# A change to a kernel

A Trainium2 kernel in raw Bass. Each change is traced through the code before it is run; then its result is given, and at the end why.

## The inputs

From the reference program:

~~~python
kernel_name = 'mk_conv_seq_d2_conv_nchw256_r2_a24d8c'
~~~

The reference program's inputs, by name, type and shape:

~~~text
x: float32 [8, 128, 32, 32]
L0_conv_theta_w: float32 [128, 128]
L0_conv_theta_b: float32 [128]
L0_conv_phi_w: float32 [128, 128]
L0_conv_phi_b: float32 [128]
L0_conv_g_w: float32 [128, 128]
L0_conv_g_b: float32 [128]
L0_conv_wz_w: float32 [128, 128]
L0_conv_wz_b: float32 [128]
L0_conv_w: float32 []
L1_conv_Wq: float32 [16, 128]
L1_conv_bq: float32 [16]
L1_conv_Wk: float32 [16, 128]
L1_conv_bk: float32 [16]
L1_conv_Wv: float32 [128, 128]
L1_conv_bv: float32 [128]
L1_conv_gamma: float32 []
L1_conv_Wf: float32 [128, 256]
L1_conv_bf: float32 [128]
~~~

## The kernel

This version passes the check below. Parts that the changes do not touch are left out, as marked.

~~~python
from contextlib import ExitStack
import concourse.bass as bass
from concourse import mybir
B, C, N, CK = 8, 128, 1024, 16
P = 128
HALF = N // 2
TPB = HALF // P
KT = N // P
CPB = 4
ROW = 32
KROWS = 3 * ROW
BLOCKS = []
for _i in range(B + 2):
    if _i < B:
        BLOCKS.append((0, _i, 0))
    _between = [(1, _i - 2, 1)] if 0 <= _i - 2 else []
    _second = [(0, _i, 1)] if _i < B else []
    BLOCKS += _second + _between if _i == B - 1 else _between + _second
    if 0 <= _i - 1 < B:
        BLOCKS.append((1, _i - 1, 0))
UNITS = TPB * len(BLOCKS)
PERIOD = 16
LOOP_FROM, LOOP_TRIPS = 20, 5
LOOP_TO = LOOP_FROM + PERIOD * LOOP_TRIPS
LAST_STEP = UNITS + 5
def block_index(layer, b, h):
    return BLOCKS.index((layer, b, h))
def _schedule():
    at = {k: ([], []) for k in range(LAST_STEP)}
    def put(k, when, *groups):
        at[k][when].extend(groups)
# ... lines 32 to 39 left out
    put(9, 1, ("g", 1, 1))
    put(10, 0, ("z", 0, 0))
    put(10, 1, ("g", 1, 2))
    put(11, 0, ("setup", 0, 0))
    put(11, 1, ("g", 1, 3))
    put(12, 0, ("y", 0, 1))
    put(12, 1, ("k", 0, 0))
    put(13, 1, ("z", 0, 1))
    put(14, 1, ("q", 0, 0))
    put(15, 0, ("f", 0, 0))
    put(15, 1, ("k", 0, 1))
    put(16, 0, ("theta", 2, 0))
    put(16, 1, ("theta", 2, 1))
    put(17, 0, ("phi", 2, 0))
    put(17, 1, ("v", 0, 0))
    put(18, 0, ("phi", 2, 1))
    put(18, 1, ("v", 0, 1))
    put(19, 0, ("v", 0, 2))
    put(19, 1, ("v", 0, 3), ("q", 0, 1))
    for i in range(2, B):
        k = LOOP_FROM + PERIOD * (i - 2)
        put(k, 0, ("y", i - 1, 0))
        put(k, 1, ("f", i - 2, 1))
        put(k + 1, 1, ("z", i - 1, 0))
        put(k + 2, 0, ("g", i, 0))
        put(k + 2, 1, ("y", i - 1, 1))
        put(k + 3, 0, ("g", i, 1))
        put(k + 3, 1, ("g", i, 2))
        put(k + 4, 0, ("g", i, 3))
        put(k + 4, 1, ("z", i - 1, 1))
        put(k + 5, 0, ("r", i - 2, 0))
        if i == B - 1:
            continue
        put(k + 6, 1, ("q", i - 1, 0))
        put(k + 7, 1, ("k", i - 1, 0))
        put(k + 8, 0, ("f", i - 1, 0))
        put(k + 8, 1, ("k", i - 1, 1))
        put(k + 9, 1, ("q", i - 1, 1))
        put(k + 10, 1, ("r", i - 2, 1))
        put(k + 11, 1, ("theta", i + 1, 0))
        put(k + 12, 0, ("theta", i + 1, 1))
        put(k + 13, 0, ("phi", i + 1, 0))
        put(k + 14, 0, ("phi", i + 1, 1))
        for n in range(4):
            put(k + 12 + n, 1, ("v", i - 1, n))
    t = LOOP_FROM + PERIOD * (B - 3)
    put(t + 7, 1, ("q", B - 2, 0))
    put(t + 8, 0, ("f", B - 2, 0))
    put(t + 8, 1, ("k", B - 2, 0))
    put(t + 9, 1, ("k", B - 2, 1))
    put(t + 10, 0, ("y", B - 1, 0))
    put(t + 11, 0, ("z", B - 1, 0))
    for n in range(4):
        put(t + 10 + n, 1, ("v", B - 2, n))
    put(t + 12, 0, ("f", B - 2, 1))
    put(t + 14, 0, ("y", B - 1, 1))
    put(t + 14, 1, ("q", B - 2, 1))
    put(t + 15, 0, ("r", B - 3, 1))
    put(t + 15, 1, ("k", B - 1, 0))
    put(t + 16, 0, ("z", B - 1, 1))
    put(t + 16, 1, ("q", B - 1, 0))
    put(t + 17, 0, ("f", B - 1, 0))
    put(t + 17, 1, ("k", B - 1, 1))
    for n in range(4):
        put(t + 18 + n, 1, ("v", B - 1, n))
    put(t + 19, 1, ("r", B - 2, 0))
    put(t + 20, 0, ("f", B - 1, 1))
    put(t + 22, 1, ("q", B - 1, 1))
    put(t + 23, 1, ("r", B - 2, 1))
    put(t + 27, 1, ("r", B - 1, 0))
    put(t + 30, 1, ("r", B - 1, 1))
    return at
SCHEDULE = _schedule()
ORDER = {}
for _k in range(LAST_STEP):
    for _g in SCHEDULE[_k][0] + SCHEDULE[_k][1]:
        ORDER[_g] = len(ORDER)
LOOP_GROUPS = sum(len(SCHEDULE[k][0] + SCHEDULE[k][1]) for k in range(LOOP_FROM))
GROUPS_PER_PERIOD = sum(len(SCHEDULE[k][0] + SCHEDULE[k][1]) for k in range(LOOP_FROM, LOOP_FROM + PERIOD))
HURRIED = {0: (6, 6, 7, 7), 1: (10, 10, 11, 11), 30: (126, 126, 127, 127), 31: (128, 128, 130, 131)}
VALUE_STEPS = [HURRIED.get(gb, tuple(TPB * gb + 6 + c for c in range(CPB))) for gb in range(len(BLOCKS))]
SPLIT_X = {3: 1, 14: 2, **{LOOP_FROM + PERIOD * (i - 2) + 9: i + 1 for i in range(2, B - 1)}}
KEEP_X = {0: 0, 5: 1, **{LOOP_FROM + PERIOD * (i - 2) + 5: i for i in range(2, B)}}
LOAD_X = {0: 1, 6: 2, **{LOOP_FROM + PERIOD * (i - 2) + 7: i + 1 for i in range(2, B - 1)}}
WARM_UP = 9
W_THETA, W_PHI, W_G, W_Z, W_F2, W_F1, W_V, W_Q = range(0, 8 * P, P)
W_K = W_Q + CK
W_COLS = 7 * P + 2 * CK
SPLIT_COLS = 5 * P
def build(nc, x, weights_t, columns, qk_bias, g_bias, gates, out):
    f32, f32r = mybir.dt.float32, mybir.dt.float32r
    ALU, ACT, AX = mybir.AluOpType, mybir.ActivationFunctionType, mybir.AxisListType
    with ExitStack() as ctx:
        def sb(name, shape, dt=f32):
            return ctx.enter_context(nc.sbuf_tensor(name, shape, dt))
        def sem(name):
            return ctx.enter_context(nc.semaphore(name))
        w_all = sb("w_all", [P, W_COLS])
        w_parts = sb("w_parts", [P, 2, SPLIT_COLS], f32r)
        w_hi, w_lo = w_parts[:, 0, :], w_parts[:, 1, :]
        wqk = sb("wqk", [P, 2, 3, ROW])
        wqk_hi = sb("wqk_hi", [P, 2, KROWS], f32r)
        wqk_lo = sb("wqk_lo", [P, 2, KROWS], f32r)
        wv = sb("wv", [P, P])
        wv_parts = sb("wv_parts", [P, 2, P], f32r)
        f_bias = sb("f_bias", [P, 1])
        g_bias_rows = sb("g_bias_rows", [P, P])
        col = sb("col", [P, 5])
        qk_b = sb("qk_b", [P, 2])
# ... lines 149 to 188 left out
        z_hi = sb("z_hi", [P, N], f32r)
        z_lo = sb("z_lo", [P, N], f32r)
# ... lines 191 to 194 left out
        def theta_of(b):
            return (v_hi, v_lo) if b == 0 else (theta_hi, theta_lo)
        def phi_of(b):
            return (z_hi, z_lo) if b == 0 else (phi_hi, phi_lo)
        def g_of(b):
            return (g_hi_0, g_lo_0) if b == 0 else (g_hi, g_lo)
        def q_of(b):
            return {B - 2: theta_lo, B - 1: theta_hi}.get(b, q_op)
        def k_of(b):
            return {B - 2: phi_lo, B - 1: phi_hi}.get(b, k_op)
        def v_of(b):
            return {B - 2: (x_hi, x_lo), B - 1: (g_hi, g_lo)}.get(b, (v_hi, v_lo))
        def f_of(b):
            return x_keep_0 if b == B - 2 else f_part
        scores = ctx.enter_context(nc.psum_tensor("scores", [P, 2, N], f32))
        trans = ctx.enter_context(nc.psum_tensor("trans", [P, N], f32))
        accum = ctx.enter_context(nc.psum_tensor("accum", [P, HALF], f32))
        misc = ctx.enter_context(nc.psum_tensor("misc", [P, HALF], f32))
# ... lines 213 to 217 left out
        consts_ready = sem("consts_ready")
# ... lines 219 to 221 left out
        wqk_made = sem("wqk_made")
        wqk_split = sem("wqk_split")
# ... lines 224 to 232 left out
        pt_lo_ready = sem("pt_lo_ready")
        pv_done = sem("pv_done")
        accum_drained = sem("accum_drained")
        r_inv_ready = sem("r_inv_ready")
        misc_ready = sem("misc_ready")
        misc_drained = sem("misc_drained")
        op_hi_ready = sem("op_hi_ready")
        proj_split = sem("proj_split")
        first_ready = sem("first_ready")
        first_hi = sem("first_hi")
        x_first = [sem("x_first_0"), sem("x_first_1")]
        x_first_hi = sem("x_first_hi")
        r_split = sem("r_split")
# ... lines 246 to 255 left out
        def units(k, it):
            return k + 1 + PERIOD * it
        def banks(k, bank, it):
            return 2 * k + bank + 1 + 2 * PERIOD * it
        def blocks(gb, it):
            return gb + 1 + (PERIOD // TPB) * it
        def chunks(gb, c, it):
            return CPB * gb + c + 1 + PERIOD * it
        def groups(group, it):
            n = ORDER[group]
            if not isinstance(it, int) and n < LOOP_GROUPS:
                kind, b, h = group
                n = max(n, ORDER[kind, b + 1, h] - GROUPS_PER_PERIOD)
            return n + 1 + GROUPS_PER_PERIOD * it
        def halves(b, h, it, each=1):
            return each * (2 * b + h + 1) + 2 * each * it
        def ops(kind, b, h, it):
            before = [g for g in ORDER if g[0] in ("q", "k") and ORDER[g] <= ORDER[(kind, b, h)]]
            return len(before) + 4 * it
        def projection(kind, b, h, it):
            return 8 * b + 4 * (kind == "phi") + 2 * h + 2 + 8 * it
        def out_count(gb, it):
            return sum(1 for n in range(gb + 1) if BLOCKS[n][0] == 1) + 2 * it
        def cols(h):
            return slice(h * HALF, (h + 1) * HALF)
        def f(ap):
            return ap.bitcast(f32)
        def steps(engine, emit):
            for k in range(LOOP_FROM):
                emit(k, 0)
            with engine.Fori(0, LOOP_TRIPS) as it:
                for k in range(LOOP_FROM, LOOP_FROM + PERIOD):
                    emit(k, it)
            for k in range(LOOP_TO, LAST_STEP):
                emit(k, 0)
        def slot(gb):
            layer, _, h = BLOCKS[gb]
            return 2 * layer + h
        def last_of_slot(gb):
            layer, b, h = BLOCKS[gb]
            return block_index(layer, b - 1, h) if b else gb - PERIOD // TPB
        def drained_block(k):
            ended = [gb for gb in range(len(BLOCKS)) if VALUE_STEPS[gb][-1] == k - 1]
            return ended[0] if ended else None
        def quarter_free(engine, kind, b, h, it):
            if kind == "g" and b == 1:
                engine.wait_ge(g_split, halves(0, h, it, 2))
            elif kind == "g" and b > 1:
                engine.wait_ge(v_split, halves(b - 2, h, it, 2))
            elif kind == "v" and b < B - 1:
                engine.wait_ge(g_split, halves(b + 1, h, it, 2))
            elif kind == "v":
                engine.wait_ge(v_split, halves(b - 1, h, it, 2))
        def value_quarter(quarter):
            full = values_full[:, :].rearrange("p (q n c) -> p q n c", q=4, n=2)
            main, cross = (misc[:, :].rearrange("p (n s c) -> p n s c", n=2, s=2)[:, :, s, :] for s in (0, 1))
            return full[:, quarter, :, :], main, cross
        def summed_block(k):
            gb, off = divmod(k - 5, TPB)
            return gb if off == 0 and 0 <= gb < len(BLOCKS) else None
        block = ctx.enter_context(nc.Block())
        @block.sync
        def _(sp):
            for h in range(2):
                sp.dma_start(x_raw[:, cols(h)], x[0, :, cols(h)]).then_inc(x_first[h], 16)
            sp.dma_start(col[:, :], columns).then_inc(small_loaded, 16)
            sp.dma_start(qk_b[:, :], qk_bias).then_inc(small_loaded, 16)
            sp.dma_start(gate[:, :], gates.partition_broadcast(P)).then_inc(small_loaded, 16)
            sp.dma_start(g_bias_rows[:, :], g_bias.partition_broadcast(P)).then_inc(small_loaded, 16)
            sp.dma_start(w_all[:, 2 * P:W_COLS], weights_t[:, 2 * P:W_COLS]).then_inc(rest_loaded, 16)
            def emit(k, it):
                if k in LOAD_X:
                    b = LOAD_X[k]
                    sp.wait_ge(x_kept, b + it)
                    sp.dma_start(x_raw[:, :], x[b + it]).then_inc(x_loaded, 16)
                gb = drained_block(k)
                if gb is not None and BLOCKS[gb][0] == 1:
                    _, b, h = BLOCKS[gb]
                    sp.wait_ge(out_ready, out_count(gb, it))
                    sp.dma_start(out[b + it, :, cols(h)], o_sb[:, cols(h)]).then_inc(stored[h], 16)
            steps(sp, emit)
            for h in range(2):
                sp.wait_ge(stored[h], 16 * B)
        @block.tensor
        def _(pe):
            def three(dst, hi_l, lo_l, hi_r, lo_r):
                nc.tensor.matmul(dst, hi_l, hi_r, start=True, stop=False)
                nc.tensor.matmul(dst, hi_l, lo_r, start=False, stop=False)
                return nc.tensor.matmul(dst, lo_l, hi_r, start=False, stop=True)
            def unit_scores(k, it):
                layer, b, h = BLOCKS[k // TPB]
                t = k % TPB
                if k >= 2:
                    pe.wait_ge(probs_ready, units(k - 2, it))
                if k == 0:
                    pe.wait_ge(proj_split, 6)
                elif t == 0 and layer == 0:
                    pe.wait_ge(proj_split, projection("phi", b, 1, it))
                if t == 0 and layer == 1:
                    ops = [("q", b, h)] + [("k", b, 0), ("k", b, 1)]
                    pe.wait_ge(misc_drained, groups(max(ops, key=ORDER.get), it))
                for half in range(2):
                    if k == 0 and half == 1:
                        pe.wait_ge(proj_split, 8)
                    dst = scores[:, k % 2, cols(half)]
                    if layer == 0:
                        queries = slice(TPB * h + t, N, KT)
                        (t_hi, t_lo), (p_hi, p_lo) = theta_of(b), phi_of(b)
                        last = three(dst, t_hi[:, queries], t_lo[:, queries], p_hi[:, cols(half)], p_lo[:, cols(half)])
                    else:
                        q0 = h * HALF + t * P
                        last = nc.tensor.matmul(dst, q_of(b)[0:KROWS, q0:q0 + P], k_of(b)[0:KROWS, cols(half)],
                                                start=True, stop=True)
                last.then_inc(scores_ready, 1)
            def unit_transposes(k, it):
                pe.wait_ge(probs_ready, units(k, it))
                for bank in range(2):
                    if k >= 1:
                        pe.wait_ge(pt_lo_ready, banks(k - 1, bank, it))
                    for n in range(4 * bank, 4 * bank + 4):
                        last = nc.tensor.transpose(trans[:, n * P:(n + 1) * P], probs[:, k % 2, n * P:(n + 1) * P],
                                                   ident[:, :])
                    last.then_inc(trans_ready, 1)
            def value_chunk(gb, c, it):
# ... lines 380 to 389 left out
                if last_block:
                    pair, part = divmod(c, 2)
                    if part == 0:
                        pe.wait_ge(pt_lo_ready, banks(TPB * gb + 2 * pair + 1, 1, it))
                    tiles, queries = range(4 * part, 4 * part + 4), slice(pair * 2 * P, (pair + 1) * 2 * P)
                dst = accum[:, queries]
                for n in tiles:
# ... lines 397 to 399 left out
                    nc.tensor.matmul(dst, hi[:, tile], p_lo, start=False, stop=False)
                    last = nc.tensor.matmul(dst, lo[:, tile], p_hi, start=False, stop=(n == KT - 1))
                last.then_inc(pv_done, 1)
            def small(group, it):
                kind, b, h = group
                if ORDER[group]:
                    pe.wait_ge(misc_drained, ORDER[group] + GROUPS_PER_PERIOD * it)
                if kind in ("theta", "phi"):
                    w0 = W_THETA if kind == "theta" else W_PHI
                    pe.wait_ge(x_split, 2 * (b + 1) + 2 * it)
                    last = three(misc[:, :], w_hi[:, w0:w0 + P], w_lo[:, w0:w0 + P], x_hi[:, cols(h)], x_lo[:, cols(h)])
                elif kind in ("g", "v"):
                    if kind == "g":
                        pe.wait_ge(x_split, 2 * (b + 1) + 2 * it)
                        m_hi, m_lo, w = x_hi, x_lo, w_parts[:, :, W_G:W_G + P]
                    else:
                        pe.wait_ge(z_split, halves(b, h // 2, it, 2))
                        m_hi, m_lo, w = z_hi, z_lo, wv_parts[:, :, :]
                    for n in range(2):
                        tile = slice((2 * h + n) * P, (2 * h + n + 1) * P)
                        c0 = 2 * n * P
                        nc.tensor.matmul(misc[:, c0:c0 + 2 * P], m_hi[:, tile], w, start=True, stop=False)
                        last = nc.tensor.matmul(misc[:, c0:c0 + P], m_lo[:, tile], w[:, 0, :], start=False, stop=True)
                elif kind == "y":
                    pe.wait_ge(accum_drained, blocks(block_index(0, b, h), it))
                    for n in range(4):
                        last = nc.tensor.transpose(misc[:, n * P:(n + 1) * P], ut[:, h, n * P:(n + 1) * P], ident[:, :])
                elif kind == "z":
                    pe.wait_ge(y_split, halves(b, h, it, 2))
                    last = three(misc[:, :], w_hi[:, W_Z:W_Z + P], w_lo[:, W_Z:W_Z + P], y_hi[:, :], y_lo[:, :])
                elif kind in ("q", "k"):
                    i = 0 if kind == "q" else 1
                    pe.wait_ge(z_split, halves(b, h, it, 2))
                    last = three(misc[0:KROWS, :], wqk_hi[:, i, :], wqk_lo[:, i, :], z_hi[:, cols(h)], z_lo[:, cols(h)])
                elif kind == "f":
                    last = three(misc[:, :], w_hi[:, W_F2:W_F2 + P], w_lo[:, W_F2:W_F2 + P],
                                 z_hi[:, cols(h)], z_lo[:, cols(h)])
                elif kind == "r":
                    pe.wait_ge(diag_ready, 2 * out_count(block_index(1, b, h), it))
                    nc.tensor.matmul(misc[:, :], ones_r[:, :], diag_hi[:, :], start=True, stop=False)
                    last = nc.tensor.matmul(misc[:, :], ones_r[:, :], diag_lo[:, :], start=False, stop=True)
                else:
                    pe.wait_ge(consts_ready, 3)
                    nc.tensor.matmul(misc[:, 0:P], w_all[:, W_V:W_V + P], w_all[:, W_F1:W_F1 + P], start=True, stop=True)
                    last = nc.tensor.matmul(misc[:, P:P + 1], w_all[:, W_F1:W_F1 + P], col[:, 3:4],
                                            start=True, stop=True)
                last.then_inc(misc_ready, 1)
            pe.wait_ge(consts_ready, 2)
            for _ in range(WARM_UP):
# ... lines 449 to 479 left out
        def _(act):
# ... lines 481 to 492 left out
            def unit_exp(k, it):
                gb, t = divmod(k, TPB)
                act.wait_ge(max_ready, units(k, it))
                if k >= 2:
                    act.wait_ge(trans_ready, banks(k - 2, 1, it))
                if t == 0 and gb >= 5:
                    act.wait_ge(r_inv_ready, blocks(last_of_slot(gb), it))
                nc.scalar.activation(probs[:, k % 2, :], scores[:, k % 2, :], ACT.Exp, bias=neg_max[:, k % 4:k % 4 + 1],
                                     accum_out=row_sum[:, slot(gb), t:t + 1]).then_inc(probs_ready, 1)
            def unit_hi(k, it):
                gb, t = divmod(k, TPB)
                for bank in range(2):
                    act.wait_ge(trans_ready, banks(k, bank, it))
                    if t == 0 and bank == 0 and gb >= 2:
                        act.wait_ge(pv_done, chunks(gb - 2, CPB - 1, it))
                    nc.scalar.activation(pt_hi[:, gb % 2, 4 * bank:4 * bank + 4, t * P:(t + 1) * P],
                                         trans[:, cols(bank)].rearrange("p (n q) -> p n q", n=4),
                                         ACT.Copy).then_inc(pt_hi_ready, 1)
            def small(group, it):
                kind, b, h = group
                if kind not in ("theta", "phi", "v", "q", "k", "f", "r"):
                    return
                act.wait_ge(misc_ready, groups(group, it))
                if kind == "v":
                    quarter, main, _ = value_quarter(h)
                    if h % 2 == 0:
                        quarter_free(act, kind, b, h // 2, it)
                    nc.scalar.activation(quarter, main, ACT.Copy).then_inc(v_copied, 1)
                    return
                if kind in ("theta", "phi"):
                    c = 0 if kind == "theta" else 1
                    if projection(kind, b, h, 0) > 4:
                        act.wait_ge(proj_split, projection(kind, b, h, it) - 4)
                    nc.scalar.activation(proj_full[:, h, :], misc[:, :], ACT.Identity,
                                         bias=col[:, c:c + 1]).then_inc(misc_drained, 1)
                elif kind in ("q", "k"):
                    dst, c = (q_of(b), 0) if kind == "q" else (k_of(b), 1)
                    nc.scalar.activation(dst[0:KROWS, cols(h)], misc[0:KROWS, :], ACT.Identity,
                                         bias=qk_b[0:KROWS, c:c + 1]).then_inc(op_hi_ready, 1)
                elif kind == "f":
                    if b > 0 and b != B - 2:
                        last = (1, b - 2 if b == B - 1 else b - 1, h)
                        act.wait_ge(out_ready, out_count(block_index(*last), it))
                    if (b, h) == (0, 0):
                        act.wait_ge(setup_done, 1)
                    nc.scalar.activation(f_of(b)[:, cols(h)], misc[:, :], ACT.Identity,
                                         bias=f_bias[:, :]).then_inc(misc_drained, 1)
                else:
                    nc.scalar.activation(r_rows[:, :], misc[:, :], ACT.Copy).then_inc(misc_drained, 1)
            def keep_x(b, it):
                act.wait_ge(x_split, 2 * b + 2 + 2 * it)
                if b >= 2:
                    act.wait_ge(misc_drained, groups(("z", b - 1, 1), it))
                dst = x_keep_0 if b == 0 else x_keep
                nc.scalar.activation(dst[:, :], x_raw[:, :], ACT.Identity, scale=keep[:, 0:1],
                                     bias=keep[:, 1:2]).then_inc(x_kept, 1)
            def emit(k, it):
                gb = drained_block(k)
                if gb is not None and BLOCKS[gb][0] == 0:
                    _, b, h = BLOCKS[gb]
                    act.wait_ge(pv_done, chunks(gb, CPB - 1, it))
                    if b > 0:
                        act.wait_ge(misc_ready, groups(("y", b - 1, h), it))
                    nc.scalar.activation(ut[:, h, :], accum[:, :], ACT.Copy).then_inc(accum_drained, 1)
                if 0 <= k - 2 < UNITS:
                    unit_hi(k - 2, it)
# ... lines 559 to 562 left out
                if k in KEEP_X:
                    if k == 0:
                        act.wait_ge(keep_made, 2)
                    keep_x(KEEP_X[k], it)
            steps(act, emit)
        @block.vector
        def _(dve):
            nc.vector.memset(ones[:, :], 1.0).then_inc(consts_ready, 1)
            nc.vector.memset(ones_r[:, :].bitcast(f32), 1.0).then_inc(consts_ready, 1)
            nc.vector.memset(wqk[:, :, :, :], 0.0).then_inc(wqk_made, 1)
            dve.wait_ge(weights_loaded, 16)
            nc.vector.tensor_copy(w_hi[:, 0:2 * P], w_all[:, 0:2 * P]).then_inc(w_split, 1)
            dve.wait_ge(w_split, 1)
            nc.vector.tensor_tensor(w_lo[:, 0:2 * P], w_all[:, 0:2 * P], f(w_hi[:, 0:2 * P]),
                                    ALU.subtract).then_inc(w_split, 1)
            for h in range(2):
                dve.wait_ge(x_first_hi, h + 1)
                nc.vector.tensor_tensor(x_lo[:, cols(h)], x_raw[:, cols(h)], f(x_hi[:, cols(h)]),
                                        ALU.subtract).then_inc(x_split, 1)
            dve.wait_ge(small_loaded, 64)
            for n, (h, i) in enumerate(((0, 0), (0, 1), (1, 0), (1, 1))):
                dve.wait_ge(first_hi, n + 1)
                hi, lo = theta_of(0) if i == 0 else phi_of(0)
                nc.vector.scalar_tensor_tensor(lo[:, cols(h)], scores[:, i, cols(h)], col[:, i:i + 1], f(hi[:, cols(h)]),
                                               ALU.add, ALU.subtract).then_inc(proj_split, 2)
            def late_setup():
                dve.wait_ge(rest_loaded, 16)
                dve.wait_ge(consts_ready, 2)
                nc.vector.tensor_scalar(qk_b[:, 0:1], qk_b[:, 0:1], CK ** -0.5, None, ALU.mult).then_inc(consts_ready, 1)
                dve.wait_ge(wqk_made, 1)
                for i, (w0, scale) in enumerate(((W_Q, CK ** -0.5), (W_K, 1.0))):
                    for n in range(3):
                        nc.vector.tensor_scalar(wqk[:, i, n, 0:CK], w_all[:, w0:w0 + CK], scale, None,
                                                ALU.mult).then_inc(wqk_made, 1)
                dve.wait_ge(wqk_made, 7)
                flat = wqk[:, :, :, :].rearrange("p i n c -> p i (n c)")
                nc.vector.tensor_copy(wqk_hi[:, :, :], flat).then_inc(wqk_split, 1)
                dve.wait_ge(wqk_split, 1)
                nc.vector.tensor_tensor(wqk_lo[:, :, :], flat, f(wqk_hi[:, :, :]), ALU.subtract).then_inc(wqk_split, 1)
            def unit_max(k, it):
                dve.wait_ge(scores_ready, units(k, it))
                if k >= 4:
                    dve.wait_ge(probs_ready, units(k - 4, it))
                nc.vector.tensor_reduce(neg_max[:, k % 4:k % 4 + 1], scores[:, k % 2, :], AX.X, ALU.max,
                                        negate=True).then_inc(max_ready, 1)
            def unit_lo(k, it):
                gb, t = divmod(k, TPB)
                for bank in range(2):
                    dve.wait_ge(pt_hi_ready, banks(k, bank, it))
                    if t == 0 and bank == 0 and gb >= 2:
                        dve.wait_ge(pv_done, chunks(gb - 2, CPB - 1, it))
                    at = (slice(None), gb % 2, slice(4 * bank, 4 * bank + 4), slice(t * P, (t + 1) * P))
                    nc.vector.tensor_tensor(pt_lo[at], trans[:, cols(bank)].rearrange("p (n q) -> p n q", n=4),
                                            f(pt_hi[at]), ALU.subtract).then_inc(pt_lo_ready, 1)
            def small(group, it):
                kind, b, h = group
                if kind in ("theta", "phi", "f", "r"):
                    return
                if kind in ("q", "k"):
                    dve.wait_ge(op_hi_ready, ops(kind, b, h, it))
                    dst, c, r0 = (q_of(b), 0, ROW) if kind == "q" else (k_of(b), 1, 2 * ROW)
                    rows = slice(r0, r0 + ROW)
                    nc.vector.scalar_tensor_tensor(dst[rows, cols(h)], misc[rows, :], qk_b[rows, c:c + 1],
                                                   f(dst[rows, cols(h)]), ALU.add,
                                                   ALU.subtract).then_inc(misc_drained, 1)
                    return
                dve.wait_ge(misc_ready, groups(group, it))
                four = misc[:, :].rearrange("p (n c) -> p n c", n=4)
                if kind in ("g", "v"):
                    quarter, main, cross = value_quarter(h)
                    if kind == "g":
                        if h % 2 == 0:
                            quarter_free(dve, kind, b, h // 2, it)
                        nc.vector.tensor_tensor(quarter, main, g_bias_rows[:, :].unsqueeze(1).broadcast_to([P, 2, P]),
                                                ALU.add).then_inc(g_biased, 1)
                        dve.wait_ge(g_biased, 4 * b + h + 1 + 4 * it)
                    else:
                        dve.wait_ge(v_copied, 4 * b + h + 1 + 4 * it)
                    nc.vector.tensor_tensor(quarter, cross, quarter, ALU.add).then_inc(misc_drained, 1)
                elif kind == "y":
                    if 2 * b + h:
                        dve.wait_ge(y_split, halves(b, h, it, 2) - 2)
                    gb = block_index(0, b, h)
                    dve.wait_ge(r_inv_ready, blocks(gb, it))
                    nc.vector.tensor_tensor(y_full[:, :].rearrange("p (n c) -> p n c", n=4), four,
                                            r_inv[:, slot(gb), :].unsqueeze(2).broadcast_to([P, 4, P]),
                                            ALU.mult).then_inc(misc_drained, 1)
                elif kind == "z":
                    if 2 * b + h:
                        dve.wait_ge(z_split, halves(b, h, it, 2) - 2)
                    dve.wait_ge(x_kept, b + 1 + it)
                    keep_of = x_keep_0 if b == 0 else x_keep
                    nc.vector.scalar_tensor_tensor(z_full[:, :], misc[:, :], gate[:, 0:1], keep_of[:, cols(h)],
                                                   ALU.mult, ALU.add).then_inc(misc_drained, 1)
                else:
                    nc.vector.scalar_tensor_tensor(f_bias[:, :], misc[:, P:P + 1], gate[:, 1:2], col[:, 4:5],
                                                   ALU.mult, ALU.add).then_inc(setup_done, 1)
                    nc.vector.tensor_scalar(wv[:, :], misc[:, 0:P], gate[:, 1:2], None,
                                            ALU.mult).then_inc(misc_drained, 1)
                    dve.wait_ge(misc_drained, groups(group, it))
                    nc.vector.tensor_copy(wv_parts[:, 0, :], wv[:, :]).then_inc(wv_split, 1)
                    dve.wait_ge(wv_split, 1)
                    nc.vector.tensor_tensor(wv_parts[:, 1, :], wv[:, :], f(wv_parts[:, 0, :]), ALU.subtract).then_inc(wv_split, 1)
            def emit(k, it):
                gb = drained_block(k)
                if gb is not None and BLOCKS[gb][0] == 1:
                    _, b, h = BLOCKS[gb]
                    dve.wait_ge(pv_done, chunks(gb, CPB - 1, it))
                    dve.wait_ge(misc_drained, groups(("r", b, h), it))
                    if b > 0:
                        dve.wait_ge(stored[h], 16 * b + 16 * it)
                    nc.vector.tensor_tensor(o_sb[:, cols(h)], accum[:, :], r_rows[:, :],
                                            ALU.mult).then_inc(accum_drained, 1)
                    dve.wait_ge(accum_drained, blocks(gb, it))
                    dve.wait_ge(misc_drained, groups(("f", b, h), it))
                    nc.vector.tensor_tensor(o_sb[:, cols(h)], o_sb[:, cols(h)], f_of(b)[:, cols(h)],
                                            ALU.add).then_inc(out_ready, 1)
                gb = summed_block(k)
                if gb is not None:
                    dve.wait_ge(probs_ready, units(TPB * gb + TPB - 1, it))
                    nc.vector.reciprocal(r_inv[:, slot(gb), :], row_sum[:, slot(gb), :]).then_inc(r_inv_ready, 1)
                if 0 <= k - 2 < UNITS:
                    unit_lo(k - 2, it)
# ... lines 686 to 696 left out
        def _(pool):
# ... lines 698 to 700 left out
            def round_to(hi, full):
                return nc.gpsimd.tensor_tensor(hi, full, zero[:, :].broadcast_to([P, full.shape[1]]), ALU.add)
            def split_x(b, it):
                pool.wait_ge(x_loaded, 16 * b + 16 * it)
                pool.wait_ge(misc_ready, groups(("g", b - 1, 3), it))
                round_to(x_hi[:, :], x_raw[:, :]).then_inc(x_split, 1)
                pool.wait_ge(x_split, 2 * b + 1 + 2 * it)
                nc.gpsimd.tensor_tensor(x_lo[:, :], x_raw[:, :], f(x_hi[:, :]), ALU.subtract).then_inc(x_split, 1)
            def parts(full, hi, lo, done, count):
                round_to(hi, full).then_inc(done, 1)
                pool.wait_ge(done, count - 1)
                nc.gpsimd.tensor_tensor(lo, full, f(hi), ALU.subtract).then_inc(done, 1)
            def small(group, it):
                kind, b, h = group
                if kind not in ("theta", "phi", "g", "v", "y", "z"):
                    return
                if kind in ("g", "v"):
                    if h % 2 == 0:
                        return
                    h = h // 2
                pool.wait_ge(misc_drained, groups(group, it))
                if kind in ("theta", "phi"):
                    hi, lo = (theta_hi, theta_lo) if kind == "theta" else (phi_hi, phi_lo)
                    parts(proj_full[:, h, :], hi[:, cols(h)], lo[:, cols(h)], proj_split, projection(kind, b, h, it))
                    return
                if kind == "g":
                    if b > 1:
                        pool.wait_ge(pv_done, chunks(block_index(0, b - 1, 1), CPB - 1, it))
                    hi, lo = g_of(b)
                    parts(values_full[:, cols(h)], hi[:, cols(h)], lo[:, cols(h)], g_split, halves(b, h, it, 2))
                elif kind == "v":
                    if b > 0 and b != B - 2:
                        last = (0, b, 1) if b == B - 1 else (1, b - 1, 1)
                        pool.wait_ge(pv_done, chunks(block_index(*last), CPB - 1, it))
                    hi, lo = v_of(b)
                    parts(values_full[:, cols(h)], hi[:, cols(h)], lo[:, cols(h)], v_split, halves(b, h, it, 2))
                elif kind == "y":
                    if 2 * b + h:
                        last = ("z", b, 0) if h else ("z", b - 1, 1)
                        pool.wait_ge(misc_ready, groups(last, it))
                    parts(y_full[:, :], y_hi[:, :], y_lo[:, :], y_split, halves(b, h, it, 2))
                else:
                    if b > 0:
                        readers = [(kind, b - 1, h) for kind in ("q", "k", "f")] + [("v", b - 1, 2 * h + 1)]
                        last = max(readers, key=ORDER.get)
                        pool.wait_ge(misc_ready, groups(last, it))
                    parts(z_full[:, :], z_hi[:, cols(h)], z_lo[:, cols(h)], z_split, halves(b, h, it, 2))
            def emit(k, it):
                if k in SPLIT_X:
                    split_x(SPLIT_X[k], it)
                gb = summed_block(k - 1)
                if gb is not None and BLOCKS[gb][0] == 1:
                    _, b, h = BLOCKS[gb]
                    n = out_count(gb, 0)
                    pool.wait_ge(r_inv_ready, blocks(gb, it))
                    if n > 1 or not isinstance(it, int):
                        last = ORDER["r", b, 0] if h else ORDER["r", b - 1, 1] if b else ORDER["r", b, 1] - GROUPS_PER_PERIOD
# ... lines 758 to 777 left out
            nc.gpsimd.tensor_scalar(keep[:, 0:1], gate[:, 0:1], -1.0, 1.0, ALU.mult, ALU.add).then_inc(keep_made, 1)
            nc.gpsimd.tensor_tensor(keep[:, 1:2], gate[:, 0:1], col[:, 2:3], ALU.mult).then_inc(keep_made, 1)
            steps(pool, emit)
def kernel(x, L0_conv_theta_w, L0_conv_theta_b, L0_conv_phi_w, L0_conv_phi_b, L0_conv_g_w, L0_conv_g_b,
# ... lines 782 to 784 left out
    import concourse.bacc as bacc
    from concourse.bass_utils import run_bass_kernel_spmd
    def a(v):
        return np.asarray(v)
    f1, f2 = a(L1_conv_Wf)[:, :C], a(L1_conv_Wf)[:, C:]
    qk = np.zeros((P, 2), np.float32)
    for n in range(3):
        qk[ROW * n:ROW * n + CK, 0] = a(L1_conv_bq)
        qk[ROW * n:ROW * n + CK, 1] = a(L1_conv_bk)
    arrays = {
        "x": np.ascontiguousarray(a(x).reshape(B, C, N)),
        "weights_t": np.ascontiguousarray(np.concatenate(
            [a(L0_conv_theta_w).T, a(L0_conv_phi_w).T, a(L0_conv_g_w).T, a(L0_conv_wz_w).T, f2.T, f1.T,
             a(L1_conv_Wv), a(L1_conv_Wq).T, a(L1_conv_Wk).T], axis=1)),
        "columns": np.ascontiguousarray(np.stack(
# ... lines 800 to 805 left out
    args = [nc.dram_tensor(f"{name}_dram", v.shape, mybir.dt.from_np(v.dtype), kind="ExternalInput").ap()
            for name, v in arrays.items()]
    out = nc.dram_tensor("out_dram", (B, C, N), mybir.dt.float32, kind="ExternalOutput").ap()
# ... lines 809 to 812 left out
~~~

## The check

Each version is built for the chip and then run in the instruction-level simulator with its race detector on. The run must end, and the outputs must be finite and agree with the reference within bounds. A version can fail by a data race, a semaphore race, a deadlock, NaN or inf, wrong values, a read of memory that it has not written, or a refusal by the build. The simulator fills memory that was never written with NaN and refuses most reads of bytes that still belong to an earlier tile. The race detector takes semaphore waits and drains, with what follows from them, as order. Queue order serves between TensorE's matmuls and transposes, except in the row-tile case below; on another engine it does not order a compute instruction's write after an earlier compute instruction's read, whatever the distance. It also counts as data races, when nothing orders them, two engines on one PSUM bank and 32-partition quadrant, reads included; two matmuls from different row tiles of one tiling mode into one bank and quadrant; and two Pool instructions in which different Q7 cores both read or both write the same 16 partitions, the cores being counted from each operand's start partition. A wait on an engine's compute instruction covers its earlier compute instructions. Most reads of SBUF or PSUM bytes last written under another tensor's name are refused, padding included.

## Change 1, to the kernel above

~~~diff
--- before.py
+++ after.py
@@ -43,11 +43,10 @@
     put(11, 0, ("setup", 0, 0))
     put(11, 1, ("g", 1, 3))
     put(12, 0, ("y", 0, 1))
-    put(12, 1, ("k", 0, 0))
+    put(12, 1, ("qk", 0, 0))
     put(13, 1, ("z", 0, 1))
-    put(14, 1, ("q", 0, 0))
     put(15, 0, ("f", 0, 0))
-    put(15, 1, ("k", 0, 1))
+    put(15, 1, ("qk", 0, 1))
     put(16, 0, ("theta", 2, 0))
     put(16, 1, ("theta", 2, 1))
     put(17, 0, ("phi", 2, 0))
@@ -55,7 +54,7 @@
     put(18, 0, ("phi", 2, 1))
     put(18, 1, ("v", 0, 1))
     put(19, 0, ("v", 0, 2))
-    put(19, 1, ("v", 0, 3), ("q", 0, 1))
+    put(19, 1, ("v", 0, 3))
     for i in range(2, B):
         k = LOOP_FROM + PERIOD * (i - 2)
         put(k, 0, ("y", i - 1, 0))
@@ -70,11 +69,9 @@
         put(k + 5, 0, ("r", i - 2, 0))
         if i == B - 1:
             continue
-        put(k + 6, 1, ("q", i - 1, 0))
-        put(k + 7, 1, ("k", i - 1, 0))
-        put(k + 8, 0, ("f", i - 1, 0))
-        put(k + 8, 1, ("k", i - 1, 1))
-        put(k + 9, 1, ("q", i - 1, 1))
+        put(k + 7, 1, ("qk", i - 1, 0))
+        put(k + 9, 1, ("qk", i - 1, 1))
+        put(k + 10, 0, ("f", i - 1, 0))
         put(k + 10, 1, ("r", i - 2, 1))
         put(k + 11, 1, ("theta", i + 1, 0))
         put(k + 12, 0, ("theta", i + 1, 1))
@@ -83,28 +80,24 @@
         for n in range(4):
             put(k + 12 + n, 1, ("v", i - 1, n))
     t = LOOP_FROM + PERIOD * (B - 3)
-    put(t + 7, 1, ("q", B - 2, 0))
     put(t + 8, 0, ("f", B - 2, 0))
-    put(t + 8, 1, ("k", B - 2, 0))
-    put(t + 9, 1, ("k", B - 2, 1))
+    put(t + 7, 1, ("qk", B - 2, 0))
+    put(t + 9, 1, ("qk", B - 2, 1))
     put(t + 10, 0, ("y", B - 1, 0))
     put(t + 11, 0, ("z", B - 1, 0))
     for n in range(4):
         put(t + 10 + n, 1, ("v", B - 2, n))
     put(t + 12, 0, ("f", B - 2, 1))
     put(t + 14, 0, ("y", B - 1, 1))
-    put(t + 14, 1, ("q", B - 2, 1))
     put(t + 15, 0, ("r", B - 3, 1))
-    put(t + 15, 1, ("k", B - 1, 0))
+    put(t + 15, 1, ("qk", B - 1, 0))
     put(t + 16, 0, ("z", B - 1, 1))
-    put(t + 16, 1, ("q", B - 1, 0))
     put(t + 17, 0, ("f", B - 1, 0))
-    put(t + 17, 1, ("k", B - 1, 1))
+    put(t + 17, 1, ("qk", B - 1, 1))
     for n in range(4):
         put(t + 18 + n, 1, ("v", B - 1, n))
     put(t + 19, 1, ("r", B - 2, 0))
     put(t + 20, 0, ("f", B - 1, 1))
-    put(t + 22, 1, ("q", B - 1, 1))
     put(t + 23, 1, ("r", B - 2, 1))
     put(t + 27, 1, ("r", B - 1, 0))
     put(t + 30, 1, ("r", B - 1, 1))
@@ -116,6 +109,8 @@
         ORDER[_g] = len(ORDER)
 LOOP_GROUPS = sum(len(SCHEDULE[k][0] + SCHEDULE[k][1]) for k in range(LOOP_FROM))
 GROUPS_PER_PERIOD = sum(len(SCHEDULE[k][0] + SCHEDULE[k][1]) for k in range(LOOP_FROM, LOOP_FROM + PERIOD))
+DRAINS = {group: 2 if group[0] == "qk" else 1 for group in ORDER}
+DRAINS_PER_PERIOD = sum(DRAINS[g] for k in range(LOOP_FROM, LOOP_FROM + PERIOD) for g in SCHEDULE[k][0] + SCHEDULE[k][1])
 HURRIED = {0: (6, 6, 7, 7), 1: (10, 10, 11, 11), 30: (126, 126, 127, 127), 31: (128, 128, 130, 131)}
 VALUE_STEPS = [HURRIED.get(gb, tuple(TPB * gb + 6 + c for c in range(CPB))) for gb in range(len(BLOCKS))]
 SPLIT_X = {3: 1, 14: 2, **{LOOP_FROM + PERIOD * (i - 2) + 9: i + 1 for i in range(2, B - 1)}}
@@ -137,9 +132,9 @@
         w_all = sb("w_all", [P, W_COLS])
         w_parts = sb("w_parts", [P, 2, SPLIT_COLS], f32r)
         w_hi, w_lo = w_parts[:, 0, :], w_parts[:, 1, :]
-        wqk = sb("wqk", [P, 2, 3, ROW])
-        wqk_hi = sb("wqk_hi", [P, 2, KROWS], f32r)
-        wqk_lo = sb("wqk_lo", [P, 2, KROWS], f32r)
+        wqk = sb("wqk", [P, 4, ROW])
+        wqk_hi = sb("wqk_hi", [P, P], f32r)
+        wqk_lo = sb("wqk_lo", [P, P], f32r)
         wv = sb("wv", [P, P])
         wv_parts = sb("wv_parts", [P, 2, P], f32r)
         f_bias = sb("f_bias", [P, 1])
@@ -236,7 +231,8 @@
         r_inv_ready = sem("r_inv_ready")
         misc_ready = sem("misc_ready")
         misc_drained = sem("misc_drained")
-        op_hi_ready = sem("op_hi_ready")
+        qk_hi_ready = sem("qk_hi_ready")
+        q_lo_ready = sem("q_lo_ready")
         proj_split = sem("proj_split")
         first_ready = sem("first_ready")
         first_hi = sem("first_hi")
@@ -269,9 +265,12 @@
             return n + 1 + GROUPS_PER_PERIOD * it
         def halves(b, h, it, each=1):
             return each * (2 * b + h + 1) + 2 * each * it
-        def ops(kind, b, h, it):
-            before = [g for g in ORDER if g[0] in ("q", "k") and ORDER[g] <= ORDER[(kind, b, h)]]
-            return len(before) + 4 * it
+        def drains(group, it):
+            n = sum(DRAINS[g] for g in ORDER if ORDER[g] <= ORDER[group])
+            if not isinstance(it, int) and ORDER[group] < LOOP_GROUPS:
+                kind, b, h = group
+                n = max(n, drains((kind, b + 1, h), 0) - DRAINS_PER_PERIOD)
+            return n + DRAINS_PER_PERIOD * it
         def projection(kind, b, h, it):
             return 8 * b + 4 * (kind == "phi") + 2 * h + 2 + 8 * it
         def out_count(gb, it):
@@ -352,8 +351,7 @@
                 elif t == 0 and layer == 0:
                     pe.wait_ge(proj_split, projection("phi", b, 1, it))
                 if t == 0 and layer == 1:
-                    ops = [("q", b, h)] + [("k", b, 0), ("k", b, 1)]
-                    pe.wait_ge(misc_drained, groups(max(ops, key=ORDER.get), it))
+                    pe.wait_ge(misc_drained, drains(("qk", b, 1), it))
                 for half in range(2):
                     if k == 0 and half == 1:
                         pe.wait_ge(proj_split, 8)
@@ -403,7 +401,7 @@
             def small(group, it):
                 kind, b, h = group
                 if ORDER[group]:
-                    pe.wait_ge(misc_drained, ORDER[group] + GROUPS_PER_PERIOD * it)
+                    pe.wait_ge(misc_drained, drains(group, it) - DRAINS[group])
                 if kind in ("theta", "phi"):
                     w0 = W_THETA if kind == "theta" else W_PHI
                     pe.wait_ge(x_split, 2 * (b + 1) + 2 * it)
@@ -427,10 +425,9 @@
                 elif kind == "z":
                     pe.wait_ge(y_split, halves(b, h, it, 2))
                     last = three(misc[:, :], w_hi[:, W_Z:W_Z + P], w_lo[:, W_Z:W_Z + P], y_hi[:, :], y_lo[:, :])
-                elif kind in ("q", "k"):
-                    i = 0 if kind == "q" else 1
+                elif kind == "qk":
                     pe.wait_ge(z_split, halves(b, h, it, 2))
-                    last = three(misc[0:KROWS, :], wqk_hi[:, i, :], wqk_lo[:, i, :], z_hi[:, cols(h)], z_lo[:, cols(h)])
+                    last = three(misc[:, :], wqk_hi[:, :], wqk_lo[:, :], z_hi[:, cols(h)], z_lo[:, cols(h)])
                 elif kind == "f":
                     last = three(misc[:, :], w_hi[:, W_F2:W_F2 + P], w_lo[:, W_F2:W_F2 + P],
                                  z_hi[:, cols(h)], z_lo[:, cols(h)])
@@ -510,7 +507,7 @@
                                          ACT.Copy).then_inc(pt_hi_ready, 1)
             def small(group, it):
                 kind, b, h = group
-                if kind not in ("theta", "phi", "v", "q", "k", "f", "r"):
+                if kind not in ("theta", "phi", "v", "qk", "f", "r"):
                     return
                 act.wait_ge(misc_ready, groups(group, it))
                 if kind == "v":
@@ -525,10 +522,14 @@
                         act.wait_ge(proj_split, projection(kind, b, h, it) - 4)
                     nc.scalar.activation(proj_full[:, h, :], misc[:, :], ACT.Identity,
                                          bias=col[:, c:c + 1]).then_inc(misc_drained, 1)
-                elif kind in ("q", "k"):
-                    dst, c = (q_of(b), 0) if kind == "q" else (k_of(b), 1)
-                    nc.scalar.activation(dst[0:KROWS, cols(h)], misc[0:KROWS, :], ACT.Identity,
-                                         bias=qk_b[0:KROWS, c:c + 1]).then_inc(op_hi_ready, 1)
+                elif kind == "qk":
+                    q, k = q_of(b), k_of(b)
+                    nc.scalar.activation(q[0:KROWS, cols(h)], misc[0:KROWS, :], ACT.Identity,
+                                         bias=qk_b[0:KROWS, 0:1]).then_inc(qk_hi_ready, 1)
+                    nc.scalar.activation(k[0:ROW, cols(h)], misc[KROWS:P, :], ACT.Identity,
+                                         bias=qk_b[KROWS:P, 0:1]).then_inc(qk_hi_ready, 1)
+                    nc.scalar.activation(k[ROW:2 * ROW, cols(h)], misc[KROWS:P, :], ACT.Identity,
+                                         bias=qk_b[KROWS:P, 0:1]).then_inc(misc_drained, 1)
                 elif kind == "f":
                     if b > 0 and b != B - 2:
                         last = (1, b - 2 if b == B - 1 else b - 1, h)
@@ -542,7 +543,7 @@
             def keep_x(b, it):
                 act.wait_ge(x_split, 2 * b + 2 + 2 * it)
                 if b >= 2:
-                    act.wait_ge(misc_drained, groups(("z", b - 1, 1), it))
+                    act.wait_ge(misc_drained, drains(("z", b - 1, 1), it))
                 dst = x_keep_0 if b == 0 else x_keep
                 nc.scalar.activation(dst[:, :], x_raw[:, :], ACT.Identity, scale=keep[:, 0:1],
                                      bias=keep[:, 1:2]).then_inc(x_kept, 1)
@@ -569,7 +570,7 @@
         def _(dve):
             nc.vector.memset(ones[:, :], 1.0).then_inc(consts_ready, 1)
             nc.vector.memset(ones_r[:, :].bitcast(f32), 1.0).then_inc(consts_ready, 1)
-            nc.vector.memset(wqk[:, :, :, :], 0.0).then_inc(wqk_made, 1)
+            nc.vector.memset(wqk[:, :, :], 0.0).then_inc(wqk_made, 1)
             dve.wait_ge(weights_loaded, 16)
             nc.vector.tensor_copy(w_hi[:, 0:2 * P], w_all[:, 0:2 * P]).then_inc(w_split, 1)
             dve.wait_ge(w_split, 1)
@@ -588,17 +589,17 @@
             def late_setup():
                 dve.wait_ge(rest_loaded, 16)
                 dve.wait_ge(consts_ready, 2)
-                nc.vector.tensor_scalar(qk_b[:, 0:1], qk_b[:, 0:1], CK ** -0.5, None, ALU.mult).then_inc(consts_ready, 1)
+                nc.vector.tensor_scalar(qk_b[0:KROWS, 0:1], qk_b[0:KROWS, 0:1], CK ** -0.5, None, ALU.mult).then_inc(consts_ready, 1)
                 dve.wait_ge(wqk_made, 1)
-                for i, (w0, scale) in enumerate(((W_Q, CK ** -0.5), (W_K, 1.0))):
-                    for n in range(3):
-                        nc.vector.tensor_scalar(wqk[:, i, n, 0:CK], w_all[:, w0:w0 + CK], scale, None,
-                                                ALU.mult).then_inc(wqk_made, 1)
-                dve.wait_ge(wqk_made, 7)
-                flat = wqk[:, :, :, :].rearrange("p i n c -> p i (n c)")
-                nc.vector.tensor_copy(wqk_hi[:, :, :], flat).then_inc(wqk_split, 1)
+                for n in range(4):
+                    w0, scale = (W_Q, CK ** -0.5) if n < 3 else (W_K, 1.0)
+                    nc.vector.tensor_scalar(wqk[:, n, 0:CK], w_all[:, w0:w0 + CK], scale, None,
+                                            ALU.mult).then_inc(wqk_made, 1)
+                dve.wait_ge(wqk_made, 5)
+                flat = wqk[:, :, :].rearrange("p n c -> p (n c)")
+                nc.vector.tensor_copy(wqk_hi[:, :], flat).then_inc(wqk_split, 1)
                 dve.wait_ge(wqk_split, 1)
-                nc.vector.tensor_tensor(wqk_lo[:, :, :], flat, f(wqk_hi[:, :, :]), ALU.subtract).then_inc(wqk_split, 1)
+                nc.vector.tensor_tensor(wqk_lo[:, :], flat, f(wqk_hi[:, :]), ALU.subtract).then_inc(wqk_split, 1)
             def unit_max(k, it):
                 dve.wait_ge(scores_ready, units(k, it))
                 if k >= 4:
@@ -618,13 +619,15 @@
                 kind, b, h = group
                 if kind in ("theta", "phi", "f", "r"):
                     return
-                if kind in ("q", "k"):
-                    dve.wait_ge(op_hi_ready, ops(kind, b, h, it))
-                    dst, c, r0 = (q_of(b), 0, ROW) if kind == "q" else (k_of(b), 1, 2 * ROW)
-                    rows = slice(r0, r0 + ROW)
-                    nc.vector.scalar_tensor_tensor(dst[rows, cols(h)], misc[rows, :], qk_b[rows, c:c + 1],
-                                                   f(dst[rows, cols(h)]), ALU.add,
-                                                   ALU.subtract).then_inc(misc_drained, 1)
+                if kind == "qk":
+                    q, k = q_of(b), k_of(b)
+                    two, three = slice(ROW, 2 * ROW), slice(2 * ROW, 3 * ROW)
+                    dve.wait_ge(qk_hi_ready, halves(b, h, it, 2) - 1)
+                    nc.vector.scalar_tensor_tensor(q[two, cols(h)], misc[two, :], qk_b[two, 0:1], f(q[two, cols(h)]),
+                                                   ALU.add, ALU.subtract).then_inc(q_lo_ready, 1)
+                    dve.wait_ge(qk_hi_ready, halves(b, h, it, 2))
+                    nc.vector.scalar_tensor_tensor(k[three, cols(h)], misc[KROWS:P, :], qk_b[0:ROW, 1:2],
+                                                   f(k[0:ROW, cols(h)]), ALU.add, ALU.subtract).then_inc(misc_drained, 1)
                     return
                 dve.wait_ge(misc_ready, groups(group, it))
                 four = misc[:, :].rearrange("p (n c) -> p n c", n=4)
@@ -659,7 +662,7 @@
                                                    ALU.mult, ALU.add).then_inc(setup_done, 1)
                     nc.vector.tensor_scalar(wv[:, :], misc[:, 0:P], gate[:, 1:2], None,
                                             ALU.mult).then_inc(misc_drained, 1)
-                    dve.wait_ge(misc_drained, groups(group, it))
+                    dve.wait_ge(misc_drained, drains(group, it))
                     nc.vector.tensor_copy(wv_parts[:, 0, :], wv[:, :]).then_inc(wv_split, 1)
                     dve.wait_ge(wv_split, 1)
                     nc.vector.tensor_tensor(wv_parts[:, 1, :], wv[:, :], f(wv_parts[:, 0, :]), ALU.subtract).then_inc(wv_split, 1)
@@ -668,13 +671,13 @@
                 if gb is not None and BLOCKS[gb][0] == 1:
                     _, b, h = BLOCKS[gb]
                     dve.wait_ge(pv_done, chunks(gb, CPB - 1, it))
-                    dve.wait_ge(misc_drained, groups(("r", b, h), it))
+                    dve.wait_ge(misc_drained, drains(("r", b, h), it))
                     if b > 0:
                         dve.wait_ge(stored[h], 16 * b + 16 * it)
                     nc.vector.tensor_tensor(o_sb[:, cols(h)], accum[:, :], r_rows[:, :],
                                             ALU.mult).then_inc(accum_drained, 1)
                     dve.wait_ge(accum_drained, blocks(gb, it))
-                    dve.wait_ge(misc_drained, groups(("f", b, h), it))
+                    dve.wait_ge(misc_drained, drains(("f", b, h), it))
                     nc.vector.tensor_tensor(o_sb[:, cols(h)], o_sb[:, cols(h)], f_of(b)[:, cols(h)],
                                             ALU.add).then_inc(out_ready, 1)
                 gb = summed_block(k)
@@ -718,7 +721,7 @@
                     if h % 2 == 0:
                         return
                     h = h // 2
-                pool.wait_ge(misc_drained, groups(group, it))
+                pool.wait_ge(misc_drained, drains(group, it))
                 if kind in ("theta", "phi"):
                     hi, lo = (theta_hi, theta_lo) if kind == "theta" else (phi_hi, phi_lo)
                     parts(proj_full[:, h, :], hi[:, cols(h)], lo[:, cols(h)], proj_split, projection(kind, b, h, it))
@@ -741,7 +744,7 @@
                     parts(y_full[:, :], y_hi[:, :], y_lo[:, :], y_split, halves(b, h, it, 2))
                 else:
                     if b > 0:
-                        readers = [(kind, b - 1, h) for kind in ("q", "k", "f")] + [("v", b - 1, 2 * h + 1)]
+                        readers = [(kind, b - 1, h) for kind in ("qk", "f")] + [("v", b - 1, 2 * h + 1)]
                         last = max(readers, key=ORDER.get)
                         pool.wait_ge(misc_ready, groups(last, it))
                     parts(z_full[:, :], z_hi[:, cols(h)], z_lo[:, cols(h)], z_split, halves(b, h, it, 2))
@@ -788,9 +791,9 @@
         return np.asarray(v)
     f1, f2 = a(L1_conv_Wf)[:, :C], a(L1_conv_Wf)[:, C:]
     qk = np.zeros((P, 2), np.float32)
-    for n in range(3):
-        qk[ROW * n:ROW * n + CK, 0] = a(L1_conv_bq)
-        qk[ROW * n:ROW * n + CK, 1] = a(L1_conv_bk)
+    for n in range(4):
+        qk[ROW * n:ROW * n + CK, 0] = a(L1_conv_bq) if n < 3 else a(L1_conv_bk)
+    qk[0:CK, 1] = a(L1_conv_bk)
     arrays = {
         "x": np.ascontiguousarray(a(x).reshape(B, C, N)),
         "weights_t": np.ascontiguousarray(np.concatenate(
~~~

### Trace

**Step 1. The hunks in order.**
- `_schedule`: `("q",…)` and `("k",…)` merge into `("qk",b,h)`. Prologue steps are 12 and 15, loop steps k+7 and k+9, tail steps t+7, t+9, t+15 and t+17. `f(i-1,0)` moves from k+8 to k+10.
- `DRAINS`, `DRAINS_PER_PERIOD`: a qk group counts 2 on `misc_drained`.
- `wqk`, `wqk_hi`, `wqk_lo`: now 128 columns, q three times and k once.
- Semaphores: `op_hi_ready` becomes `qk_hi_ready` and `q_lo_ready`.
- `ops` becomes `drains`, and every `misc_drained` wait is rewritten with it.
- PE: one `three(misc[:, :], …)` for qk.
- ACT: three activations, on `misc[0:96]` and twice on `misc[96:128]`.
- `late_setup`: scales `qk_b[0:96, 0:1]` and makes four weight pieces.
- DVE: two subtractions, reading `misc[32:64]` and `misc[96:128]`.
- Pool: the readers list uses "qk".
- Host: `qk` column 0 holds bq three times then bk; column 1 holds bk in rows 0:16.

**Step 2. Are the counts right?** Loop groups by step: 20 y, f; 21 z; 22 g, y; 23 g, g; 24 g, z; 25 r; 27 qk; 29 qk; 30 f, r; 31 theta; 32 theta, v; 33 phi, v; 34 phi, v; 35 v. That is 22 groups and 24 drains. With L drains before the loop, qk(1,0) ends at L+12, qk(1,1) at L+14, f(1,0) at L+15 and r(0,1) at L+16. PE's wait for its own group is `drains(group, it) - DRAINS[group]`, the total before it, so groups stay serial.

**Step 3. Can a wait land halfway through a qk group?** After f(0,0) come 10 drains up to the loop (qk 2, then eight others), so its count is L-10. Inside the loop `max` takes L+15-24 = L-9, the midpoint of qk(0,1), where either ACT or DVE may supply the increment. The DVE wait on it follows `dve.wait_ge(misc_drained, drains(("r", b, h), it))`, L+10 for r(0,0). The midpoint is long past there, so this wait decides nothing. On trip 1 the value is L+15, exactly f(1,0).

**Step 4. Scores of layer 1.** Block 6 is (1,0,1), units 24 to 27. Its wait is max(L-8, L-10) = L-8 at trip 0 and L+16 at trip 1. The latter is r(0,1) of step 30, well before step 40. Block 8, unit 32, waits L+14, posted after step 29. In the tail, unit 112 needs qk(6,1) of step 109 and unit 120 needs qk(7,1) of step 117. All come earlier. The first, unit 16, needs qk(0,1) at (15,1), the slot that k(0,1) held. PE's emit is left out, but the needed slot did not move.

**Step 5. Are `q_op` and `k_op` overwritten early?** qk(1,0) at (27,1) writes columns 0:512 of both. `k_op` was last read by units up to 27, and k(1,0) was written from this same slot. `q_op` columns 0:512 were last read by block 4. qk(1,1) at 29 comes after block 6. In the tail, qk(6,0) at (107,1) also writes `phi_lo`, last read by unit 107; q(6,0) already wrote `theta_lo`, with the same last reader, from that slot. TensorE matmuls complete in order, and ACT waits on `misc_ready`.

**Step 6. Values and operands.** q rows become hi, lo, hi; k rows 0:32 and 32:64 are hi and 64:96 lo. The product is hi·hi + lo·hi + hi·lo. Pad columns are zero from the memset, and pad biases are zero. The bias of k is read unscaled at `qk_b[96:128, 0:1]`, as scaling stops at row 96. DVE's second operation has two SBUF inputs, `qk_b[0:ROW, 1:2]` and `k[0:ROW]`, both in quadrant 0, as the Trainium skill's rule on SBUF inputs of one Vector instruction wants. Its tensor input from PSUM is a single one. Rows 0:96 of k are all written before scores.

**Step 7. `qk_hi_ready`.** ACT alone increments it, twice per group. DVE waits on 2(2b+h+1)-1 and then 2(2b+h+1): 1 and 2 for (0,0), 5 and 6 for (1,0), 31 and 32 for (7,1). The loop adds 4 per trip, which matches.

**Step 8. Do ACT and DVE meet in a quadrant of `misc`?** `misc` is [128, 512] fp32, one 2 KiB bank. The ACT sequence is:
- A1 reads `misc[0:96]`, quadrants 0 to 2, then `qk_hi_ready`.
- A2 reads `misc[96:128]`, quadrant 3, then `qk_hi_ready`.
- A3 reads `misc[KROWS:P, :]`, quadrant 3, then `misc_drained`.

The DVE sequence is:
- D1 waits for A1 and reads `misc[32:64]`, quadrant 1, then `q_lo_ready`.
- D2 waits for `halves(b, h, it, 2)`, which is A2, and reads `misc[KROWS:P, :]`, quadrant 3.

D1 beside A2 or A3 touches different quadrants, so it is clean. D2 against A2 is ordered by the wait. What about D2 against A3? A3 has no wait before it at all. D2 waits only for A2, and a wait on A2 covers instructions before it, not A3 behind it. The only other new semaphore, `q_lo_ready`, is incremented by D1 and waited on in no printed line. Even a wait on it would concern D1, not D2. Both A3 and D2 post `misc_drained` afterwards, and neither waits for the other. So A3 and D2 are unordered readers of one bank and one quadrant, in every qk group, starting with qk(0,0) at step 12.

The Trainium skill's PSUM page says that two engines on one bank and 32-partition quadrant at once raise a collision, reads against reads included. The check counts the pair as a race. It is also likely in time: D2's wait opens just as A2 completes and ACT proceeds to A3, with D2 held back only by D1.

**Step 9. Remaining places.** f(1,0) at step 30 writes `f_part` after block 4 is drained at step 26, and its `out_ready` wait stands. z(1,0) on Pool has last reader v(0,1), and the keys with b+1 exist. The wait on `wqk_split` is not in a printed line, so it is left undecided; the first use stays at step 12.

**Step 10. Weighing.** Counts, values and buffer reuse hold. The unordered pair A3 and D2 on quadrant 3 of `misc` exists on every schedule and is met at the first qk group, before any output. No printed line makes the build refuse or the kernel hang before it. The forecast is a data race of the PSUM bank kind between the third activation and the second subtraction.

Verdict before the run: it fails with a data race (chance of passing: 4 in 100).

### Result

The version failed with a data race.

~~~text
PsumBankConflict: PSUM bank conflict (core 0): DVE READ(misc) and the earlier Activation READ(misc) both use PSUM bank 7, partitions 96-127, and nothing orders them: the earlier instruction is Activation instruction #53 and engine DVE is only synchronized with Activation instructions through #52.
Prior Instruction I-2393 : ACT Activation out=[dt.float32r@k_op_set+32768:[[1024, 32], [1, 512]]] in=[dt.float32@misc_set+49152:[[512, 32], [1, 512]], dt.float32@qk_b_set+192:[[2, 32], [1, 1]], 1, 0] func=ActivationFunctionType.Identity  update:S[misc_drained]++1
Current Instruction I-3288 : DVE TensorScalarPtr wait:S[qk_hi_ready]>=2 out=[dt.float32r@k_op_set+65536:[[1024, 32], [1, 512]]] in=[dt.float32@misc_set+49152:[[512, 32], [1, 512]], dt.float32@qk_b_set+1:[[2, 32], [1, 1]], dt.float32@k_op_set:[[1024, 32], [1, 512]]] op0=AluOpType.add reverse0=False op1=AluOpType.subtract reverse1=False apply_transpose=False is_tensor_scalar_addr=False is_scalar_tensor_tensor=True is_tensor_tensor_scan=False negate_second_output=False  update:S[misc_drained]++1
~~~

## Trying a fix

Step 8 of the trace found this fault. Its A3 is Activation #53, I-2393, reading misc partitions 96-127 in bank 7. Its D2 is I-3288, whose qk_hi_ready>=2 covers Activation only through #52. D2 needs A3's increment, which misc_drained already carries.

~~~diff
--- before.py
+++ after.py
@@ -626,5 +626,5 @@
                     nc.vector.scalar_tensor_tensor(q[two, cols(h)], misc[two, :], qk_b[two, 0:1], f(q[two, cols(h)]),
                                                    ALU.add, ALU.subtract).then_inc(q_lo_ready, 1)
-                    dve.wait_ge(qk_hi_ready, halves(b, h, it, 2))
+                    dve.wait_ge(misc_drained, drains(group, it) - 1)
                     nc.vector.scalar_tensor_tensor(k[three, cols(h)], misc[KROWS:P, :], qk_b[0:ROW, 1:2],
                                                    f(k[0:ROW, cols(h)]), ALU.add, ALU.subtract).then_inc(misc_drained, 1)
~~~

PE starts a qk group at drains minus 2, so only the third activation can bring minus 1. The second subtraction then follows all three activations, which also covers its read of k[0:ROW]. The activations wait for nothing from this group's subtractions, so no cycle arises, and every count stays. Remaining risk lies in faults behind the first qk group, among them waits in left-out lines. Chance of passing: 87 in 100.

The patched version passed the check.

The run confirms that ordering the second subtraction after the third activation removes the conflict, and that no further fault shows in the simulator; the patched version was not run on a chip. The patch cures the fault. It gives up the overlap of those two reads. Letting the third activation post `qk_hi_ready` in place of `misc_drained`, with three posts per group there and one drain per `qk` group, would order the same pair; that was not run. `q_lo_ready` still has no printed wait.

## Why change 1 failed

The deciding rule is in the Trainium skill's PSUM page and in the check: two engines on one bank and 32-partition quadrant must be ordered, reads included. The kernel before the change had one activation per `q` or `k` group, and `op_hi_ready` covered it.

A chip would be harmed when the two reads overlap: the skill page measures ScalarE read with VectorE read as raising `PSUM_COLLISION` and mostly returning wrong data. This kernel on a chip: not run.

The trace in hindsight. Step 8 decided it. One sentence of it says too much: the third activation does have a wait before it, ACT's wait on `misc_ready` ahead of the first activation. That wait concerns TensorE, and no wait on the group's DVE reads stands before it. Steps 2, 3 and 7 hold when recounted. Steps 4 and 5 rest partly on the left-out `emit`, and step 9 leaves the `wqk_split` wait undecided. The first run stopped at the first `qk` group and did not settle steps 4 and 5. The patched version keeps the merged schedule, the weight layout and the doubled `misc_drained` count, and passes the simulator, so the midpoint wait of step 3 ran to its end. There the midpoint of a `qk` group is now supplied by ACT, with DVE second.

To carry over. When an engine gains an extra read of a PSUM tile after the increment that another engine waits for, list every access by bank and quadrant and check that each one in a quadrant that the other engine touches is ordered against that engine's access, reads against reads included. Accesses in other quadrants need no such order.
